# A change to a kernel

A Trainium2 kernel in raw Bass. Each change is traced through the code before it is run; then its result is given, and at the end why.

## The inputs

The reference program's inputs, by name, type and shape:

~~~text
L0_attn_hidden: float32 [4, 1024, 256]
L0_attn_Wq: float32 [256, 256]
L0_attn_Wk: float32 [256, 256]
L0_attn_Wv: float32 [256, 256]
L0_attn_Wo: float32 [256, 256]
L0_ffn_gate_w: float32 [8, 256]
L0_ffn_lb_bias: float32 [8]
L0_ffn_expert_gate_w: float32 [8, 128, 256]
L0_ffn_expert_up_w: float32 [8, 128, 256]
L0_ffn_expert_down_w: float32 [8, 256, 128]
L0_ffn_shared_gate_w: float32 [256, 256]
L0_ffn_shared_up_w: float32 [256, 256]
L0_ffn_shared_down_w: float32 [256, 256]
~~~

## The kernel

This version passes the check below. Parts that the changes do not touch are left out, as marked.

~~~python
from contextlib import ExitStack
import concourse.bass as bass
from concourse import mybir
F32 = mybir.dt.float32
F32R = mybir.dt.float32r
I32 = mybir.dt.int32
BF16 = mybir.dt.bfloat16
ALU = mybir.AluOpType
ACT = mybir.ActivationFunctionType
AX = mybir.AxisListType
P = 128
D = 256
KT = D // P
H, HD = 16, 16
WIN = 64
GT = 256
TPG = GT // P
BPG = GT // WIN
HPT = P // HD
QH = HPT // 2
E = 8
EI = 128
MASKED = -1.0e30
EPS = 1e-5
K = 2
ZR = D + 2
def expert_tiles(T):
    return -(-((K * T + E * (P - 1)) // P) // 8) * 8
def constants(T):
    at, c = {}, 0
    for name, n in (("token", T // P), ("before", P), ("region", E), ("expert", E), ("lower", E * E),
                    ("upto", E * E), ("tile_rows", T // P), ("tile", expert_tiles(T)), ("choice", K), ("odd", 1), ("quad", HPT // 2)):
        at[name] = (c, n)
        c += n
    return at, c
def layer(nc, x, wqkvo, wgate, bias, wffn, identity, consts, out):
    T = x.shape[0]
    NT = T // P
    NG = T // GT
    GPB = 1024 // GT
    XC = 8
    NS = wffn.shape[1] - E
    NTS = expert_tiles(T)
    REGION = T + P
    GA = 7
    NW = E + NS
    at, NCONST = constants(T)
    with ExitStack() as ctx:
        def sb(name, shape, dt=F32):
            return ctx.enter_context(nc.sbuf_tensor(name, shape, dt))
        def sem(name):
            return ctx.enter_context(nc.semaphore(name))
        def f(ap):
            return ap.bitcast(F32)
# ... lines 55 to 68 left out
        rmax = sb("rmax", [P, 2, P])
        negm = sb("negm", [32, 2, 32])
        negs = sb("negs", [2 * 32, 2, 32], F32R)
        rden = sb("rden", [P, KT, WIN])
        odd_head = sb("odd_head", [P, WIN], I32)
# ... lines 74 to 93 left out
        before = sb("before", [P, P], BF16)
# ... lines 95 to 100 left out
        seen = sb("seen", [P, E], BF16)
# ... lines 102 to 114 left out
        ps = ctx.enter_context(nc.psum_tensor("ps", [P, 8, 512], F32))
        S = [ps[:, 2 * i:2 * i + 2, :] for i in range(2)]
# ... lines 117 to 128 left out
        def const(name):
            return cst[:, at[name][0]:at[name][0] + at[name][1]]
# ... lines 131 to 136 left out
        PV, RT, BANK_A, BANK_B = 4, 5, 6, 7
# ... lines 138 to 160 left out
        s_S, s_R, s_RT = sem("scores_in_psum"), sem("block_maxima"), sem("maxima_transposed")
        s_nm, s_nh, s_nl = sem("neg_max"), sem("neg_max_hi"), sem("neg_max_lo")
        s_mr = [sem("mrow_loaded_0"), sem("mrow_loaded_1")]
        s_M, s_P = sem("scores_shifted"), sem("probs_ready")
        s_pv, s_own, s_rd, s_o = sem("pv_in_psum"), sem("own_heads"), sem("denominators"), sem("o_ready")
        s_oTh, s_oTl = sem("oT_hi"), sem("oT_lo")
        s_wo, s_x2 = sem("attention_out_in_psum"), sem("x2_ready")
        s_zTp, s_zTh, s_zTl = sem("zT_in_psum"), sem("zT_hi"), sem("zT_lo")
# ... lines 169 to 189 left out
        z_slots = nc.dram_tensor("z_slots", (E * REGION + P, ZR), F32, kind="Internal").ap()
        y_rows = nc.dram_tensor("y_rows", (K * T, D), F32, kind="Internal").ap()
        zT_dram = nc.dram_tensor("zT_scratch", (NG, P, 2 * KT * GT), F32, kind="Internal").ap()
        def wait_apart(eng, s, value):
            if not isinstance(value, int):
                value = eng.to_reg(value)
                eng.wait_ge(s_w, 16)
            eng.wait_ge(s, value)
        def after(eng, s, value):
            if not isinstance(value, int) or value > 0:
                eng.wait_ge(s, value)
        def weights_at(w):
            return (w + E) % NW
        def weights_in(g):
            return {2: (0, 1), 3: (2, 3), NG - 4: (4, 5), NG - 3: (6, 7), NG - 2: (8, 9)}.get(g, ())
# ... lines 205 to 214 left out
        def sweep_tiles(eng, tile, begin=None):
            def eight(q, first, last):
                if begin:
                    begin(q)
                for m in range(8):
                    tile(q, m, first, last)
            eight(0, True, False)
            with eng.Fori(1, NTS // 8 - 1) as q:
                eight(q, False, False)
            eight(NTS // 8 - 1, False, True)
        def later(q, m, d):
            return 8 * q + m + d, 2 * q + (m + d) // 4, (m + d) % 4
        XPC = NT // XC
        with nc.Block() as block:
            @block.sync
            def _(eng):
# ... lines 231 to 238 left out
                def load_x(i):
                    eng.dma_start(xs[:, i * XPC:(i + 1) * XPC, :],
                                  xv[:, i * XPC:(i + 1) * XPC, :]).then_inc(s_x[i], 16)
                for i in range(1, XC):
                    load_x(i)
                def load_weights(w):
                    after(eng, s_wFl, w - 1)
                    eng.dma_start(wraw_of[:, w % 2, :], wffn[:, weights_at(w), :]).then_inc(s_wf[w % 2], 16)
                load_weights(0)
                load_weights(1)
                def load_mrow(b, pb):
                    for t, s in ((0, s_nh), (1, s_nl)):
                        eng.wait_ge(s, b + 1)
                        eng.dma_start(f(mrow[t:t + 65:64, pb, :]).rearrange("m (a c) -> m a c", c=32),
                                      f(negs[32 * t:32 * t + 32, pb, :])).then_inc(s_mr[pb], 16)
                def store_zt(G):
                    eng.wait_ge(s_zTl, G + 1)
                    eng.wait_ge(s_zTh, G + 1)
                    dst = zT_dram[G] if isinstance(G, int) else zT_dram[bass.ds(G, 1), :, :].rearrange("o p c -> p (o c)")
                    eng.dma_start(dst, f(zT[:, :, :, :]).rearrange("p a k c -> p (a k c)")).then_inc(s_zst, 16)
                def step(g, place, par, old, ahead):
                    for n in range(BPG):
                        if ahead or n < BPG - 1:
                            load_mrow(BPG * g + n + 1, (n + 1) % 2)
                        if n == 3 and isinstance(g, int) and g >= 2:
                            for w in weights_in(NG - 4 if g == 3 else g + 1):
                                load_weights(w)
                        if n == 2 and old >= 2:
                            store_zt(g - 2)
                def prologue():
                    eng.wait_ge(s_pad, 1)
                    load_mrow(0, 0)
                def epilogue():
                    eng.wait_ge(s_S, BPG * NG)
                    eng.wait_ge(s_zst, 32)
                    for g in range(2):
                        eng.dma_start(f(qy[:, g, :, :, :]).rearrange("p a k c -> p (a k c)"), zT_dram[g]).then_inc(s_zt[g], 16)
                    store_zt(NG - 2)
                    store_zt(NG - 1)
                    eng.wait_ge(s_zst, 16 * NG)
# ... lines 279 to 289 left out
                def rows_of(q):
                    eng.load(row_regs, tile_row[0:1, bass.ds(8 * q, 8)])
                def load_rows(q8, m8, first, last):
                    t, q, m = later(q8, m8, 0)
                    row = eng.snap(row_regs[m8], min_val=0, max_val=E * REGION)
                    read = (t - 3, 2 * (t - 3)) if isinstance(t, int) else (eng.to_reg(t - 3), eng.to_reg(2 * (t - 3)))
                    after(eng, s_T, read[0])
                    after(eng, s_df, read[1])
                    eng.dma_start(zin[:, m, :], z_slots[bass.ds(row, P), :]).then_inc(s_zin[m], 16)
# ... lines 299 to 301 left out
                def load_experts_rows(g, par):
                    for j in range(K):
                        eng.dma_start(ya[par][:, j, :, :], yv[:, j, bass.ds(TPG * g, TPG), :]).then_inc(s_ya[par], 16)
# ... lines 305 to 308 left out
                def store_out(g, m, more):
                    eng.wait_ge(s_cb, g + 1)
                    eng.dma_start(ov[:, bass.ds(TPG * g, TPG), :], xs[:, bass.ds(TPG * g, TPG), :]).then_inc(s_out, 16)
                    if more:
                        load_experts_rows(g + 4, m)
# ... lines 314 to 317 left out
                    store_out(NG - 4 + m, m, False)
                eng.wait_ge(s_out, 16 * NG)
            @block.gpsimd
            def _(eng):
                count = [0]
                def chain(ins):
                    count[0] += 1
                    ins.then_inc(s_pool, 1)
                    eng.wait_ge(s_pool, count[0])
                chain(eng.memset(mhalf[:, :], -0.5))
                chain(eng.memset(epsb[:, :], EPS))
                def rstd_of(which, value):
                    eng.wait_ge(s_st[which], TPG * value)
                    eng.tensor_tensor(rstd[:, which, :], mv[:, which, :, 1], epsb[:, :], ALU.add).then_inc(s_ve[which], 1)
                    eng.wait_ge(s_ve[which], value)
                    eng.tensor_tensor(rstd[:, which, :], rstd[:, which, :], mhalf[:, :], ALU.pow).then_inc(s_rs[which], 1)
                rstd_of(0, 1)
                eng.memset(f(mrow[:, :, :]), 0.0).then_inc(s_pad, 1)
                rstd_of(0, 2)
                eng.memset(rmax[:, :, :], 0.0).then_inc(s_pad, 1)
                chain(eng.memset(onesf[:, :], 1.0))
                chain(eng.memset(maskf[:, :], 0.0))
                for lo in (0, 64):
                    for c, q, base in ((0, 1, -1), (64, -1, 0)):
                        sl = maskf[lo:lo + 64, c:c + 64]
                        chain(eng.affine_select(out=sl, in_=sl, compare_op=ALU.is_ge, fill=MASKED, base=base,
                                                pattern=[[q, WIN]], channel_multiplier=-q))
                chain(eng.tensor_copy(window_mask[:, :], maskf[:, :]))
                chain(eng.memset(maskf[:, 0:64], MASKED))
                chain(eng.tensor_copy(mask_first[:, :], maskf[:, :]))
                eng.wait_ge(s_id, 16)
                eng.wait_ge(s_const, 48)
                chain(eng.tensor_copy(identb[:, :], identf[:, :]))
                chain(eng.tensor_copy(before[:, :], const("before")))
                chain(eng.tensor_copy(odd_head[:, :], const("odd").to_broadcast([P, WIN])))
                chain(eng.memset(onesb[:, :], 1.0))
                chain(eng.memset(seen[:, :], 0.0))
                chain(eng.memset(fill[:, 0:D], 0.0))
                chain(eng.memset(fill[:, D:D + 1], 1.0 * K * T))
                chain(eng.memset(fill[:, D + 1:D + 2], -1.0))
                eng.memset(f(ones2[:, :]), 1.0).then_inc(s_setup, 1)
                eng.wait_ge(s_setup, 1)
                def scatter(G, par):
                    wait_apart(eng, s_ix, G + 1)
                    for t in range(TPG):
                        for j in range(K):
                            eng.indirect_dma_start(z_slots, bass.IndirectOffsetOnAxis(ap=slot[:, par, j, t:t + 1], axis=0),
                                                   z[:, par, t, :], None, bounds_check=E * REGION - 1,
                                                   oob_is_err=False).then_inc(s_sc, 16)
                def oT_lo(G, par):
                    eng.wait_ge(s_oTh, G + 1)
                    eng.tensor_tensor(oT[:, 1, :, :, :].rearrange("p c b q -> p c (b q)"), o[:, par, :, :],
                                      f(oT[:, 0, :, :, :]).rearrange("p c b q -> p c (b q)"),
                                      ALU.subtract).then_inc(s_oTl, 1)
                def step(g, place, par, old, ahead):
                    if old:
                        oT_lo(g - 1, 1 - par)
                    if ahead == 2:
                        rstd_of(0, g + 3)
                    if old == 3:
                        scatter(g - 3, 1 - par)
                    if old:
                        rstd_of(1, g)
                    if isinstance(g, int):
                        for w in weights_in(g):
                            eng.wait_ge(s_wFh, w + 1)
                            eng.tensor_tensor(wF[1][:, weights_at(w), :], wraw_of[:, w % 2, :],
                                              f(wF[0][:, weights_at(w), :]), ALU.subtract).then_inc(s_wFl, 1)
                def prologue():
                    pass
                def epilogue():
                    oT_lo(NG - 1, 1)
                    scatter(NG - 3, 1)
                    rstd_of(1, NG)
                    scatter(NG - 2, 0)
                    scatter(NG - 1, 1)
                sweep(eng, step, prologue, epilogue)
                def rows_out(q8, m8, first, last):
                    t, q, m = later(q8, m8, 0)
                    wait_apart(eng, s_y1, t + 1)
                    wait_apart(eng, s_ds, t + 1)
                    eng.indirect_dma_start(y_rows, bass.IndirectOffsetOnAxis(ap=dest[:, m:m + 1], axis=0),
                                           yo[:, m, :], None, bounds_check=K * T - 1, oob_is_err=False
                                           ).then_inc(s_ysc[m], 16)
                sweep_tiles(eng, rows_out)
                def combine(q, m):
                    wait_apart(eng, s_ya[m], 16 * K * (q + 1))
                    eng.tensor_tensor(ya[m][:, 0, :, :], ya[m][:, 0, :, :], ya[m][:, 1, :, :], ALU.add).then_inc(s_yy, 1)
                with eng.Fori(0, NG // 4) as q:
                    for m in range(4):
                        combine(q, m)
            @block.tensor
            def _(eng):
                def product(out, lhsT, rhs, start, stop, skip=False):
                    for n, (a, b) in enumerate(((0, 0), (0, 1), (1, 0))):
                        mm = eng.matmul(out, lhsT(a), rhs(b), start=start and n == 0,
                                        stop=stop and n == 2, skip_group_check=skip)
                    return mm
                def bank(n):
                    return ps[:, n, :].rearrange("p (a c) -> p a c", a=2)
                def transposes(src, out_bank, s_done):
                    for k in range(KT):
                        for t in range(TPG):
                            mm = eng.transpose(bank(out_bank)[:, k, t * P:(t + 1) * P],
                                               src[:, t, k * P:(k + 1) * P], identf[:, :])
                    mm.then_inc(s_done, 1)
                def yT_of(G):
                    eng.wait_ge(s_yz[0], TPG * (G + 1))
                    transposes(y, BANK_A, s_yTp)
                def q_of(G):
                    eng.wait_ge(s_yTl, G + 1)
                    for m in range(KT):
                        for k in range(KT):
                            mm = product(bank(BANK_A)[:, m, :], lambda a: wA[:, a, 0, k, m * P:(m + 1) * P],
                                         lambda b: yT[:, b, k, :], k == 0, k == KT - 1)
                    mm.then_inc(s_qp, 1)
                def k_of(G, to=BANK_A):
                    if to == BANK_A:
                        eng.wait_ge(s_bd, G + 1)
# ... lines 437 to 442 left out
                def v_of(G, read=s_k):
                    eng.wait_ge(read, G + 1)
                    for t in range(TPG):
                        for k in range(KT):
                            mm = product(bank(BANK_A)[:, t, :], lambda a: yT[:, a, k, t * P:(t + 1) * P],
                                         lambda b: wA[:, b, 2, k, :], k == 0, k == KT - 1)
                    mm.then_inc(s_vp, 1)
# ... lines 450 to 462 left out
                def maxima_T(b, n):
                    eng.wait_ge(s_R, b + 1)
                    if n is not None:
                        eng.wait_ge(s_nm, b)
                    eng.transpose(ps[:, RT, 0:P], rmax[:, (n or 0) % 2, :], identf[:, :]).then_inc(s_RT, 1)
                def shift_of(b, g, n):
                    eng.wait_ge(s_mr[n % 2], 32 * (2 * g + n // 2 + 1))
                    for c in range(2):
                        mm = eng.matmul(S[n % 2][:, c, :], ones2[64 * c:64 * c + 64, :], mrow[64 * c:64 * c + 64, n % 2, :],
                                        start=False, stop=True, skip_group_check=True)
                    mm.then_inc(s_M, 1)
# ... lines 474 to 495 left out
                def zT_of(G, par):
                    eng.wait_ge(s_x2, TPG * (G + 1))
                    eng.wait_ge(s_yz[1], TPG * (G + 1))
                    transposes(z[:, par], BANK_B, s_zTp)
# ... lines 500 to 508 left out
                def places_of(G):
# ... lines 510 to 516 left out
                    eng.matmul(out[1], onesb[:, :], seen[:, :], start=False, stop=True).then_inc(s_cum, 1)
                def step(g, place, par, old, ahead):
                    for n in range(BPG):
                        b = BPG * g + n
                        n2, par2 = (n + 1) % BPG, par if n < BPG - 1 else 1 - par
                        if ahead or n < BPG - 1:
                            if n == BPG - 1:
                                eng.wait_ge(s_bd, g + 2)
                                eng.wait_ge(s_k, g + 2)
                                eng.wait_ge(s_halo, g + 1)
                            if old or n:
                                eng.wait_ge(s_P, b)
                            first = n == BPG - 1 and place == GPB - 1
                            scores_of(b + 1, par2, n2, mask_first if first else window_mask)
                        if n == 1:
                            eng.wait_ge(s_v, g + 1)
                        if old or n:
                            pv_of(b - 1, 1 - par if n == 0 else par, (n - 1) % BPG, old or n > 1)
                        if n == 2 and old == 3:
                            eng.wait_ge(s_ix, g - 2)
                        if ahead or n < BPG - 1:
                            maxima_T(b + 1, n2)
                        shift_of(b, g, n)
                        if n == 0:
                            if ahead:
                                q_of(g + 1)
                        if n == 1:
                            if ahead:
                                k_of(g + 1)
                            if old:
                                wo_of(g - 1)
                            if old == 3:
                                eng.wait_ge(s_nm, b + 2)
                                places_of(g - 3)
                        if n == 2:
                            if ahead:
                                v_of(g + 1)
                            if old >= 2:
                                eng.wait_ge(s_x2, TPG * g)
                                logits_of(g - 2)
                        if n == 3:
                            if ahead == 2:
                                eng.wait_ge(s_v, g + 2)
                                yT_of(g + 2)
                            if old:
                                if old >= 2:
                                    eng.wait_ge(s_lg, g - 1)
                                zT_of(g - 1, 1 - par)
                def prologue():
                    eng.wait_ge(s_id, 16)
                    yT_of(0)
                    eng.wait_ge(s_wAl, 1)
                    q_of(0)
                    k_of(0, BANK_B)
                    eng.wait_ge(s_wAl, 2)
                    v_of(0, s_bd)
                    eng.wait_ge(s_v, 1)
                    yT_of(1)
                    eng.wait_ge(s_setup, 1)
                    eng.wait_ge(s_pad, 2)
                    eng.wait_ge(s_bd, 1)
                    eng.wait_ge(s_k, 1)
                    scores_of(0, 0, 0, mask_first)
                    maxima_T(0, None)
# ... lines 581 to 599 left out
                def epilogue():
                    eng.wait_ge(s_nm, BPG * NG)
                    places_of(NG - 3)
                    pv_of(BPG * NG - 1, 1, BPG - 1, True)
                    eng.wait_ge(s_wFl, NW)
                    gate_up(0)
                    gate_up(1)
                    wo_of(NG - 1)
                    down(0)
                    eng.wait_ge(s_x2, TPG * NG)
                    logits_of(NG - 2)
                    gate_up(2)
                    eng.wait_ge(s_lg, NG - 1)
                    zT_of(NG - 1, 1)
                    eng.wait_ge(s_ix, NG - 2)
                    places_of(NG - 2)
                    down(1)
                    gate_up(3)
                    logits_of(NG - 1)
                    down(2)
                    gate_up(4)
                    eng.wait_ge(s_ix, NG - 1)
                    places_of(NG - 1)
                    down(3)
                    gate_up(5)
                    eng.wait_ge(s_ix, NG)
                    eng.matmul(ps[:, RT, 288:288 + E], onesb[:, :], seen[:, :], start=True, stop=True).then_inc(s_cnt, 1)
# ... lines 627 to 634 left out
                def experts_of(first, half):
                    eng.load(expert_regs[4 * half:4 * half + 4], tile_ei[0:1, bass.ds(first, 4)])
                def weights(e, a, c0, c1):
                    return wF[a][:, bass.ds(e, 1), c0:c1].rearrange("p o c -> p (o c)")
                def rows_T(t, q, m):
                    eng.wait_ge(s_zin[m], 16 * (q + 1))
                    after(eng, s_zl, t - 1)
                    for k in range(KT):
                        mm = eng.transpose(ps[:, 4 + m % 2, k * P:(k + 1) * P], zin[:, m, k * P:(k + 1) * P], identf[:, :])
                    mm.then_inc(s_T, 1)
# ... lines 645 to 652 left out
                def hidden_T(t, q, m):
                    eng.wait_ge(s_h1, t + 1)
                    if isinstance(t, int) and t == 1:
                        eng.wait_ge(s_tw, 1)
                    after(eng, s_hTl, t - 1)
                    eng.transpose(ps[:, 6 + m % 2, 0:P], h1[:, m % 2, 1, :], identf[:, :]).then_inc(s_hT, 1)
# ... lines 659 to 672 left out
                        experts_of(8 * q + 4, 1)
                    if m == 5 and not last:
                        experts_of(8 * q + 8, 0)
                    hidden_T(*later(q, m, 0))
                    if not (first and m == 0):
                        tile_down(*later(q, m, -1), m + 7)
                rows_T(0, 0, 0)
                rows_T(1, 0, 1)
                down(NS * GA - 2)
                experts_of(0, 0)
                tile_gate_up(0, 0, 0, 0)
                down(NS * GA - 1)
                eng.wait_ge(s_hf, NS * GA)
                sweep_tiles(eng, tile)
                eng.wait_ge(s_h1, NTS)
                gate_up(NS * GA)
                tile_down(NTS - 1, NTS // 4 - 1, 3, 7)
                eng.wait_ge(s_y1, NTS)
                for i in range(NS * GA, NS * NG):
                    if i + 1 < NS * NG:
                        gate_up(i + 1)
                    down(i)
            @block.scalar
            def _(eng):
                def flat(ap):
                    return ap.rearrange("p a k c -> p (a k c)")
                def hi_of(dst, src_bank, s_in, s_out, G):
                    eng.wait_ge(s_in, G + 1)
                    eng.copy(dst, ps[:, src_bank, :].rearrange("p (a c) -> p a c", a=2)).then_inc(s_out, 1)
                def v_copy(G, par):
                    if isinstance(G, int) and G == 0:
                        eng.wait_ge(s_v1, 2)
                    eng.wait_ge(s_vp, G + 1)
                    src = ps[:, BANK_A, :].rearrange("p (t c) -> p t c", t=TPG)
                    eng.copy(vt[:, par, :, :], src)
                    eng.copy(vm[64:P, par, :, :], src[0:64])
                    eng.copy(vm[0:64, par, 1, :], src[64:P, 0])
                    eng.copy(vm[0:64, 1 - par, 0, :], src[64:P, 1]).then_inc(s_v, 1)
                def q_by_heads(G, par):
                    eng.wait_ge(s_qp, G + 1)
                    for h in range(QH):
                        copied = eng.activation(bd[:, par, :, :, h, :],
                                                ps[:, BANK_A, :].rearrange("p (m n q) -> p m n q", m=KT, n=BPG),
                                                ACT.Copy, scale=const("quad")[:, h:h + 1])
                    copied.then_inc(s_bd, 1)
                def k_copy(G, par, at=BANK_A):
                    eng.wait_ge(s_kp, G + 1)
                    eng.copy(kT[:, par, :, 1:BPG + 1, :].rearrange("p k b c -> p k (b c)"),
                             ps[:, at, :].rearrange("p (a c) -> p a c", a=2)).then_inc(s_k, 1)
                def exp_of(b, n, first):
                    eng.wait_ge(s_M, b + 1)
                    if not (first and n < 2):
                        eng.wait_ge(s_pv, b - 1)
                    eng.activation(probs[:, n % 2, :], S[n % 2].rearrange("p a c -> p (a c)"), ACT.Exp,
                                   scale=HD ** -0.5).then_inc(s_P, 1)
                def oT_hi(G, par):
                    eng.wait_ge(s_o, BPG * (G + 1))
                    after(eng, s_wo, G)
                    eng.copy(oT[:, 0, :, :, :].rearrange("p c b q -> p c (b q)"), o[:, par, :, :]).then_inc(s_oTh, 1)
                def zT_hi(G, stored):
                    if stored:
                        eng.wait_ge(s_zst, 16 * G)
                    hi_of(zT[:, 0, :, :], BANK_B, s_zTp, s_zTh, G)
                def step(g, place, par, old, ahead):
                    for n in range(BPG):
                        if old == 0 and n == 0:
                            eng.wait_ge(s_wAl, 2)
                        exp_of(BPG * g + n, n, old == 0)
                        if n == 0 and ahead:
                            q_by_heads(g + 1, 1 - par)
                        if n == 0 and old:
                            oT_hi(g - 1, 1 - par)
                        if n == 1 and ahead:
                            eng.wait_ge(s_k, g + 1)
                            eng.copy(kT[:, 1 - par, :, 0, :], kT[:, par, :, BPG, :]).then_inc(s_halo, 1)
                            k_copy(g + 1, 1 - par)
                        if n == 2 and ahead:
                            v_copy(g + 1, 1 - par)
                        if n in (1, 2) and isinstance(g, int):
                            for w in weights_in(g)[n - 1:n]:
                                eng.wait_ge(s_wf[w % 2], 16 * (w // 2 + 1))
                                eng.copy(wF[0][:, weights_at(w), :], wraw_of[:, w % 2, :]).then_inc(s_wFh, 1)
                        if n == 3 and ahead == 2:
                            hi_of(yT[:, 0, :, :], BANK_A, s_yTp, s_yTh, g + 2)
                        if n == 3 and old:
                            zT_hi(g - 1, old >= 2)
                def prologue():
                    for h in range(2):
                        eng.wait_ge((s_w, s_w2)[h], 16)
                        eng.copy(wA[:, 0, 2 * h:2 * h + 2, :, :].rearrange("p w k c -> p (w k c)"),
                                 wraw[:, h * 1024:(h + 1) * 1024]).then_inc(s_wA, 1)
                        if h == 0:
                            hi_of(yT[:, 0, :, :], BANK_A, s_yTp, s_yTh, 0)
                    eng.wait_ge(s_const, 48)
                    q_by_heads(0, 0)
                    k_copy(0, 0, BANK_B)
                    v_copy(0, 0)
                    hi_of(yT[:, 0, :, :], BANK_A, s_yTp, s_yTh, 1)
                def silu_of(i):
                    eng.wait_ge(s_gu, i + 1)
                    after(eng, s_hf, i - 1)
                    eng.activation(sg[:, i % NS, :], ps[:, i % NS, 0:GT], ACT.Silu).then_inc(s_sg, 1)
                def hidden_hi_of(i):
                    eng.wait_ge(s_hf, i + 1)
                    after(eng, s_yd, i - 1)
                    eng.copy(hh[:, i % NS, 0, :], hf[:, i % NS, :]).then_inc(s_hh, 1)
                    g = i // NS
                    if i % NS == NS - 1:
                        later_groups = [n for n in range(g + 1, NG) if zt_order[n] == zt_order[g]][:1]
                        for n in later_groups:
                            eng.dma_start(f(zt_of[n][0]), zT_dram[n].rearrange("p (a k c) -> p a k c", a=2, k=KT)
                                          ).then_inc(zt_of[n][1], 16)
                def epilogue():
                    silu_of(0)
                    oT_hi(NG - 1, 1)
                    hidden_hi_of(0)
                    silu_of(1)
                    hidden_hi_of(1)
                    silu_of(2)
                    zT_hi(NG - 1, True)
                    hidden_hi_of(2)
                sweep(eng, step, prologue, epilogue)
                def rows_hi(t, q, m):
                    eng.wait_ge(s_T, t + 1)
                    after(eng, s_g1, t - 1)
                    eng.copy(z1[:, m % 2, 0, :], ps[:, 4 + m % 2, 0:D]).then_inc(s_zh, 1)
                for i in range(3, NS * GA):
                    silu_of(i)
                    if i == NS * GA - 1:
                        rows_hi(0, 0, 0)
                        rows_hi(1, 0, 1)
                    hidden_hi_of(i)
                    if i == 4:
                        eng.wait_ge(s_rk, 10 * NG)
                        eng.activation(esc, logits[:, :, :], ACT.Sigmoid).then_inc(s_esc, 1)
                eng.wait_ge(s_wo, NG)
                for n in range(2, 5):
                    g = GA + n
                    eng.dma_start(f(zt_of[g][0]), zT_dram[g].rearrange("p (a k c) -> p a k c", a=2, k=KT)
                                  ).then_inc(zt_of[g][1], 16)
                def silu(t, q, m):
                    eng.wait_ge(s_g1, t + 1)
                    after(eng, s_h1, t - 1)
                    eng.activation(h1[:, m % 2, 0, :], ps[:, m % 2, 0:P], ACT.Silu).then_inc(s_s1, 1)
                def hidden_hi(t, q, m):
                    eng.wait_ge(s_hT, t + 1)
                    after(eng, s_d1, t - 1)
                    eng.copy(hT[:, m % 2, 0, :], ps[:, 6 + m % 2, 0:P]).then_inc(s_hTh, 1)
                def scaled(t, q, m):
                    eng.wait_ge(s_d1, t + 1)
                    after(eng, s_ysc[m], 16 * q)
                    w = tile_w[:, t:t + 1] if isinstance(t, int) else tile_w[:, bass.ds(t, 1)]
                    eng.activation(yo[:, m, :], ps[:, 2 + m % 2, 0:D], ACT.Copy, scale=w).then_inc(s_y1, 1)
                def tile(q, m, first, last):
                    if not (last and m >= 6):
                        rows_hi(*later(q, m, 2))
                    if not (last and m == 7):
                        silu(*later(q, m, 1))
                    hidden_hi(*later(q, m, 0))
                    if not (first and m == 0):
                        scaled(*later(q, m, -1))
                silu(0, 0, 0)
                eng.wait_ge(s_tw, 1)
                sweep_tiles(eng, tile)
                scaled(NTS - 1, NTS // 4 - 1, 3)
                for i in range(NS * GA, NS * NG):
                    silu_of(i)
                    hidden_hi_of(i)
            @block.vector
            def _(eng):
                def lo_of(dst, hi, src_bank, s_in, s_out, G):
                    eng.wait_ge(s_in, G + 1)
                    eng.tensor_tensor(dst, ps[:, src_bank, :].rearrange("p (a c) -> p a c", a=2), f(hi),
                                      ALU.subtract).then_inc(s_out, 1)
                def statistics(which, G):
                    for t in range(TPG):
                        eng.bn_stats(stats[:, which, t, :], xs[:, bass.ds(TPG * G + t, 1), :].rearrange("p o d -> p (o d)")
                                     ).then_inc(s_bn[which], 1)
                    for t in range(TPG):
                        wait_apart(eng, s_bn[which], TPG * G + t + 1)
                        eng.bn_aggr(mv[:, which, t, :], stats[:, which, t, :]).then_inc(s_st[which], 1)
                def normalise(which, G, par=0, sent=False):
                    if which == 1 and sent:
                        eng.wait_ge(s_sc, 64 * (G - 1))
                    eng.wait_ge(s_rs[which], G + 1)
                    for t in range(TPG):
                        eng.tensor_scalar((y, z[:, par])[which][:, t, 0:D],
                                          xs[:, bass.ds(TPG * G + t, 1), :].rearrange("p o d -> p (o d)"),
                                          mv[:, which, t, 0:1], rstd[:, which, t:t + 1], ALU.subtract, ALU.mult
                                          ).then_inc(s_yz[which], 1)
                    if which == 1:
                        eng.tensor_copy(z[:, par, :, D], cst[:, bass.ds(TPG * G, TPG)]).then_inc(s_tok, 1)
                def maxima(b, n):
                    eng.wait_ge(s_S, b + 1)
                    eng.tensor_reduce(rmax[:, n % 2, 0:32], S[n % 2].rearrange("p a (c q) -> p (a c) q", q=32), AX.X,
                                      ALU.max, apply_transpose=True).then_inc(s_R, 1)
                def neg_max(b, n):
                    eng.wait_ge(s_RT, b + 1)
                    eng.tensor_reduce(negm[:, n % 2, :], ps[0:32, RT, 0:P].rearrange("p (g q) -> p q g", g=4), AX.X,
                                      ALU.max, negate=True).then_inc(s_nm, 1)
                    eng.wait_ge(s_nm, b + 1)
                    eng.tensor_copy(negs[0:32, n % 2, :], negm[:, n % 2, :]).then_inc(s_nh, 1)
                    eng.wait_ge(s_nh, b + 1)
                    eng.tensor_tensor(negs[32:64, n % 2, :], negm[:, n % 2, :], f(negs[0:32, n % 2, :]),
                                      ALU.subtract).then_inc(s_nl, 1)
                def o_of(b, par, n):
                    wait_apart(eng, s_pv, b + 1)
                    eng.copy_predicated(pv_both[:, :, 0, :], odd_head[:, :].unsqueeze(1).to_broadcast([P, 2 * KT, WIN]),
                                        pv_both[:, :, 1, :]).then_inc(s_own, 1)
                    eng.wait_ge(s_own, b + 1)
                    eng.reciprocal(rden[:, :, :], pv[:, 1, :, 0, :]).then_inc(s_rd, 1)
                    eng.wait_ge(s_rd, b + 1)
                    eng.tensor_tensor(o[:, par, :, WIN * n:WIN * (n + 1)], pv[:, 0, :, 0, :], rden[:, :, :],
                                      ALU.mult).then_inc(s_o, 1)
                def residual(G):
                    eng.wait_ge(s_wo, G + 1)
                    for t in range(TPG):
                        xt = xs[:, bass.ds(TPG * G + t, 1), :].rearrange("p o d -> p (o d)")
                        eng.tensor_tensor(xt, xt, ps[:, BANK_B, t * D:(t + 1) * D], ALU.add).then_inc(s_x2, 1)
                    wait_apart(eng, s_x2, TPG * (G + 1))
                def logits_add(G):
                    eng.wait_ge(s_lgp, G + 1)
                    eng.tensor_reduce(logits[:, bass.ds(TPG * G, TPG), :],
                                      ps[:, BANK_B, 0:32].rearrange("p (t a e) -> p t e a", t=2, a=2), AX.X,
                                      ALU.add).then_inc(s_lg, 1)
                def link(ins, value):
                    ins.then_inc(s_rk, 1)
                    eng.wait_ge(s_rk, value)
                def comparisons(G):
                    lg = logits[:, bass.ds(TPG * G, TPG), :]
                    other = lg.unsqueeze(2).to_broadcast([P, TPG, E, E])
                    own = lg.unsqueeze(3).to_broadcast([P, TPG, E, E])
                    lower = const("lower").rearrange("p (e f) -> p e f", e=E).unsqueeze(1).to_broadcast([P, TPG, E, E])
                    eng.wait_ge(s_lg, G + 1)
                    link(eng.tensor_tensor(lg, lg, biasb[:, :].unsqueeze(1).to_broadcast([P, TPG, E]), ALU.add), 10 * G + 1)
                    eng.tensor_tensor(cmp_gt[:, :, :, :], other, own, ALU.is_gt).then_inc(s_rk, 1)
                    link(eng.tensor_tensor(cmp_eq[:, :, :, :], other, own, ALU.is_equal), 10 * G + 3)
                    link(eng.tensor_tensor(cmp_eq[:, :, :, :], cmp_eq[:, :, :, :], lower, ALU.mult), 10 * G + 4)
                def ranks(G):
                    link(eng.tensor_tensor(cmp_gt[:, :, :, :], cmp_gt[:, :, :, :], cmp_eq[:, :, :, :], ALU.add), 10 * G + 5)
                    link(eng.tensor_reduce(rank[:, :, :], cmp_gt[:, :, :, :], AX.X, ALU.add), 10 * G + 6)
                    eng.tensor_scalar(sel[:, bass.ds(TPG * G, TPG), :], rank[:, :, :], 1.0 * K, None,
                                      ALU.is_lt).then_inc(s_rk, 1)
                    eng.tensor_tensor(chosen[:, :, :, :], rank[:, :, :].unsqueeze(1).to_broadcast([P, K, TPG, E]),
                                      const("choice").unsqueeze(2).unsqueeze(3).to_broadcast([P, K, TPG, E]),
                                      ALU.is_equal).then_inc(s_rk, 1)
                def first_expert(G, par):
                    eng.wait_ge(s_rk, 10 * G + 8)
                    link(eng.tensor_tensor(cmp_gt[:, :, 0, :], chosen[:, 0, :, :],
                                           const("expert").unsqueeze(1).to_broadcast([P, TPG, E]), ALU.mult), 10 * G + 9)
                    link(eng.tensor_reduce(z[:, par, :, D + 1], cmp_gt[:, :, 0, :], AX.X, ALU.add), 10 * G + 10)
                def routing(G, par):
                    comparisons(G)
                    ranks(G)
                    first_expert(G, par)
                def places(G, par):
                    eng.wait_ge(s_cum, G + 1)
                    eng.tensor_tensor(slots[:, :, :], ps[:, RT, 256:256 + TPG * E].rearrange("p (t e) -> p t e", e=E),
                                      const("region").unsqueeze(1).to_broadcast([P, TPG, E]), ALU.add).then_inc(s_sl, 1)
                    eng.tensor_tensor(seen[:, :], seen[:, :], sel[:, bass.ds(TPG * G, 1), :].rearrange("p o e -> p (o e)"),
                                      ALU.add).then_inc(s_sl, 1)
                    eng.wait_ge(s_sl, 5 * G + 2)
                    eng.tensor_tensor(slot_of[:, :, :, :], slots[:, :, :].unsqueeze(1).to_broadcast([P, K, TPG, E]),
                                      chosen[:, :, :, :], ALU.mult).then_inc(s_sl, 1)
                    eng.tensor_tensor(seen[:, :], seen[:, :], sel[:, bass.ds(TPG * G + 1, 1), :].rearrange("p o e -> p (o e)"),
                                      ALU.add).then_inc(s_sl, 1)
                    eng.wait_ge(s_sl, 5 * G + 4)
                    eng.tensor_reduce(slot_f[:, :, :], slot_of[:, :, :, :], AX.X, ALU.add).then_inc(s_sl, 1)
                    eng.wait_ge(s_sl, 5 * G + 5)
                    eng.tensor_copy(slot[:, par, :, :], slot_f[:, :, :]).then_inc(s_ix, 1)
                def step(g, place, par, old, ahead):
                    for n in range(BPG):
                        b = BPG * g + n
                        n2 = (n + 1) % BPG
                        if n == 2 and old == 3:
                            places(g - 3, 1 - par)
                        if ahead or n < BPG - 1:
                            maxima(b + 1, n2)
                        if n == 0 and old == 3:
                            comparisons(g - 3)
                        if n == 1 and old == 3:
                            ranks(g - 3)
                        if n == 3 and old:
                            normalise(1, g - 1, 1 - par, old == 3)
                        if ahead or n < BPG - 1:
                            neg_max(b + 1, n2)
                        if n == 1 and old == 3:
                            first_expert(g - 3, 1 - par)
                        if n == BPG - 1 and ahead == 0:
                            routing(NG - 3, 1)
                        if old or n:
                            o_of(b - 1, par if n else 1 - par, (n - 1) % BPG)
                        if n == 2 and old:
                            residual(g - 1)
                        if n == 0:
                            if ahead == 2:
                                for c in (1,) if old == 0 else range(2, XC) if old == 2 else ():
                                    eng.wait_ge(s_x[c], 16)
                                statistics(0, g + 2)
                        if n == 1:
                            if ahead == 2:
                                normalise(0, g + 2)
                        if n == 2:
                            if old:
                                statistics(1, g - 1)
                            if old >= 2:
                                logits_add(g - 2)
                        if n == 3:
                            if ahead == 2:
                                lo_of(yT[:, 1, :, :], yT[:, 0, :, :], BANK_A, s_yTh, s_yTl, g + 2)
                            if old:
                                lo_of(zT[:, 1, :, :], zT[:, 0, :, :], BANK_B, s_zTh, s_zTl, g - 1)
                def prologue():
                    eng.memset(vm[:, :, :, :], 0.0).then_inc(s_v1, 1)
                    eng.memset(kT[:, 0, :, 0, :], 0.0).then_inc(s_v1, 1)
                    eng.wait_ge(s_x[0], 16)
                    statistics(0, 0)
                    normalise(0, 0)
                    def weights_lo(h):
                        eng.wait_ge(s_wA, h + 1)
                        eng.tensor_tensor(wA[:, 1, 2 * h:2 * h + 2, :, :].rearrange("p w k c -> p (w k c)"),
                                          wraw[:, h * 1024:(h + 1) * 1024],
                                          f(wA[:, 0, 2 * h:2 * h + 2, :, :]).rearrange("p w k c -> p (w k c)"),
                                          ALU.subtract).then_inc(s_wAl, 1)
                    weights_lo(0)
                    lo_of(yT[:, 1, :, :], yT[:, 0, :, :], BANK_A, s_yTh, s_yTl, 0)
                    statistics(0, 1)
                    weights_lo(1)
                    normalise(0, 1)
                    lo_of(yT[:, 1, :, :], yT[:, 0, :, :], BANK_A, s_yTh, s_yTl, 1)
                    eng.wait_ge(s_const, 48)
                    eng.memset(f(wG[:, 1, :, 1, :]), 0.0).then_inc(s_wG, 1)
                    eng.tensor_copy(wG[:, 0, :, 0, :], graw[:, :, :]).then_inc(s_wG, 1)
                    eng.tensor_copy(wG[:, 1, :, 0, :], graw[:, :, :]).then_inc(s_wG, 1)
                    eng.wait_ge(s_wG, 3)
                    eng.tensor_tensor(wG[:, 0, :, 1, :], graw[:, :, :], f(wG[:, 0, :, 0, :]), ALU.subtract).then_inc(s_wG, 1)
                    eng.wait_ge(s_pad, 2)
                    maxima(0, 0)
                    neg_max(0, 0)
                def hidden_of(i):
                    eng.wait_ge(s_sg, i + 1)
                    after(eng, s_hl, i - 1)
                    e = i % NS
                    eng.tensor_tensor(hf[:, e, :], sg[:, e, :], ps[:, e, GT:2 * GT], ALU.mult).then_inc(s_hf, 1)
                def accumulate(i):
                    g, e = i // NS, i % NS
                    eng.wait_ge(s_yd, i + 1)
                    after(eng, s_acc, i)
                    xg = xs[:, TPG * g:TPG * (g + 1), :].rearrange("p t d -> p (t d)")
                    eng.tensor_tensor(xg, xg, ps[:, 2 + e, :], ALU.add).then_inc(s_acc, 1)
                def hidden_lo_of(i):
                    e = i % NS
                    eng.wait_ge(s_hh, i + 1)
                    eng.tensor_tensor(hh[:, e, 1, :], hf[:, e, :], f(hh[:, e, 0, :]), ALU.subtract).then_inc(s_hl, 1)
                def epilogue():
                    places(NG - 3, 1)
                    o_of(BPG * NG - 1, 1, BPG - 1)
                    hidden_of(0)
                    hidden_lo_of(0)
                    hidden_of(1)
                    residual(NG - 1)
                    statistics(1, NG - 1)
                    accumulate(0)
                    logits_add(NG - 2)
                    hidden_lo_of(1)
                    hidden_of(2)
                    normalise(1, NG - 1, 1, True)
                    routing(NG - 2, 0)
                    lo_of(zT[:, 1, :, :], zT[:, 0, :, :], BANK_B, s_zTh, s_zTl, NG - 1)
                    places(NG - 2, 0)
                    accumulate(1)
                    hidden_lo_of(2)
                    hidden_of(3)
                    logits_add(NG - 1)
                    routing(NG - 1, 1)
                    accumulate(2)
                    hidden_lo_of(3)
                    hidden_of(4)
                    places(NG - 1, 1)
                sweep(eng, step, prologue, epilogue)
                count = [0]
                def link(ins):
                    count[0] += 1
                    ins.then_inc(s_rt, 1)
                    eng.wait_ge(s_rt, count[0])
                tokens, tiles, tiles_end, mean_w = (counts[:, i, :] for i in range(4))
                def over_tiles(ap):
                    return ap.unsqueeze(1).to_broadcast([P, NTS, E])
                def count_tiles():
# ... lines 1062 to 1071 left out
                def tile_table():
                    link(eng.tensor_tensor(table[0], const("tile").unsqueeze(2).to_broadcast([P, NTS, E]),
                                           over_tiles(tiles_end), ALU.is_ge))
                    link(eng.tensor_reduce(tile_e[:, :], table[0], AX.X, ALU.add))
                    link(eng.tensor_tensor(table[0], table[0], over_tiles(tiles), ALU.mult))
                    link(eng.tensor_reduce(tile_w[:, :], table[0], AX.X, ALU.add))
                def tile_places():
                    link(eng.tensor_tensor(tile_w[:, :], const("tile"), tile_w[:, :], ALU.subtract))
                    link(eng.tensor_scalar(table[0][:, :, 0], tile_e[:, :], 1.0 * REGION, None, ALU.mult))
                    link(eng.tensor_scalar(tile_w[:, :], tile_w[:, :], 1.0 * P, None, ALU.mult))
# ... lines 1082 to 1086 left out
                def token_weights():
                    eng.wait_ge(s_esc, 1)
                    link(eng.tensor_tensor(esc, esc, sel[:, :, :], ALU.mult))
                    link(eng.tensor_reduce(token_sum, esc, AX.X, ALU.add))
                def weight_sums():
                    link(eng.tensor_scalar(token_sum, token_sum, 1e-8, None, ALU.add))
                    link(eng.reciprocal(token_sum, token_sum))
                    link(eng.tensor_tensor(esc, esc, token_sum.unsqueeze(2).to_broadcast([P, NT, E]), ALU.mult))
                    eng.tensor_reduce(wsum, esc.rearrange("p t e -> p e t"), AX.X, ALU.add).then_inc(s_cs, 1)
                def mean_weights():
                    eng.wait_ge(s_tot, 1)
                    link(eng.tensor_scalar(mean_w, tokens, 1.0, None, ALU.max))
                    link(eng.reciprocal(mean_w, mean_w))
                    link(eng.tensor_tensor(mean_w, mean_w, ps[:, BANK_B, 0:E], ALU.mult))
                def tile_weights():
                    link(eng.tensor_tensor(table[1], tile_e[:, :].unsqueeze(2).to_broadcast([P, NTS, E]),
                                           over_tiles(const("expert")), ALU.is_equal))
                    link(eng.tensor_tensor(table[1], table[1], over_tiles(mean_w), ALU.mult))
                    eng.tensor_reduce(tile_w[:, :], table[1], AX.X, ALU.add).then_inc(s_tw, 1)
                between = {4: count_tiles, 5: tile_table, 6: tile_places, 7: token_weights, 8: weight_sums, 9: mean_weights,
                           10: tile_weights}
                def rows_lo(t, q, m):
                    eng.wait_ge(s_zh, t + 1)
                    eng.tensor_tensor(z1[:, m % 2, 1, :], ps[:, 4 + m % 2, 0:D], f(z1[:, m % 2, 0, :]),
                                      ALU.subtract).then_inc(s_zl, 1)
                def destinations(t, q, m):
                    eng.wait_ge(s_zin[m], 16 * (q + 1))
# ... lines 1114 to 1131 left out
                def hidden(t, q, m):
                    eng.wait_ge(s_s1, t + 1)
                    after(eng, s_hT, t - 1)
                    eng.tensor_tensor(h1[:, m % 2, 1, :], h1[:, m % 2, 0, :], ps[:, m % 2, P:2 * P], ALU.mult).then_inc(s_h1, 1)
                def hidden_lo(t, q, m):
                    eng.wait_ge(s_hTh, t + 1)
                    eng.tensor_tensor(hT[:, m % 2, 1, :], ps[:, 6 + m % 2, 0:P], f(hT[:, m % 2, 0, :]),
                                      ALU.subtract).then_inc(s_hTl, 1)
                def destinations_int(t, q, m):
                    eng.wait_ge(s_df, 2 * t + 2)
                    after(eng, s_ysc[m], 16 * q)
                    eng.tensor_copy(dest[:, m:m + 1], dest_f[:, m:m + 1]).then_inc(s_ds, 1)
# ... lines 1144 to 1154 left out
                def combined(g):
                    eng.wait_ge(s_yy, g + 1)
                    eng.wait_ge(s_acc, NS * (max(g, GA - 1) + 1))
                    eng.tensor_tensor(xs[:, TPG * g:TPG * (g + 1), :], xs[:, TPG * g:TPG * (g + 1), :],
                                      ya[g % 4][:, 0, :, :], ALU.add).then_inc(s_cb, 1)
# ... lines 1160 to 1170 left out
def kernel(**inputs):
# ... lines 1172 to 1175 left out
    def transposed(w):
        return w.T.reshape(KT, P, w.shape[0]).transpose(1, 0, 2)
# ... lines 1178 to 1183 left out
    def expert(gate, up, down):
        return np.concatenate([np.stack([transposed(gate), transposed(up)], 2).reshape(P, -1), down.T], 1)
# ... lines 1186 to 1190 left out
    T = x.shape[0] * x.shape[1]
# ... lines 1192 to 1205 left out
    at, n = constants(T)
# ... lines 1207 to 1220 left out
    args = [nc.dram_tensor(k, v.shape, my.dt.from_np(v.dtype), kind="ExternalInput").ap() for k, v in arrays.items()]
    args.append(nc.dram_tensor("out", arrays["x"].shape, my.dt.float32, kind="ExternalOutput").ap())
# ... lines 1223 to 1226 left out
~~~

## The check

Each version is built for the chip and then run in the instruction-level simulator with its race detector on. The run must end, and the outputs must be finite and agree with the reference within bounds. A version can fail by a data race, a semaphore race, a deadlock, NaN or inf, wrong values, a read of memory that it has not written, or a refusal by the build. The simulator fills memory that was never written with NaN and refuses most reads of bytes that still belong to an earlier tile.

## Change 1, to the kernel above

~~~diff
--- before.py
+++ after.py
@@ -719,6 +719,9 @@
                     eng.wait_ge(s_kp, G + 1)
                     eng.copy(kT[:, par, :, 1:BPG + 1, :].rearrange("p k b c -> p k (b c)"),
                              ps[:, at, :].rearrange("p (a c) -> p a c", a=2)).then_inc(s_k, 1)
+                def neg_max_hi(b, n):
+                    eng.wait_ge(s_nm, b + 1)
+                    eng.copy(negs[0:32, n % 2, :], negm[:, n % 2, :]).then_inc(s_nh, 1)
                 def exp_of(b, n, first):
                     eng.wait_ge(s_M, b + 1)
                     if not (first and n < 2):
@@ -738,6 +741,8 @@
                         if old == 0 and n == 0:
                             eng.wait_ge(s_wAl, 2)
                         exp_of(BPG * g + n, n, old == 0)
+                        if ahead or n < BPG - 1:
+                            neg_max_hi(BPG * g + n + 1, n + 1)
                         if n == 0 and ahead:
                             q_by_heads(g + 1, 1 - par)
                         if n == 0 and old:
@@ -768,6 +773,7 @@
                     k_copy(0, 0, BANK_B)
                     v_copy(0, 0)
                     hi_of(yT[:, 0, :, :], BANK_A, s_yTp, s_yTh, 1)
+                    neg_max_hi(0, 0)
                 def silu_of(i):
                     eng.wait_ge(s_gu, i + 1)
                     after(eng, s_hf, i - 1)
@@ -870,8 +876,7 @@
                     eng.wait_ge(s_RT, b + 1)
                     eng.tensor_reduce(negm[:, n % 2, :], ps[0:32, RT, 0:P].rearrange("p (g q) -> p q g", g=4), AX.X,
                                       ALU.max, negate=True).then_inc(s_nm, 1)
-                    eng.wait_ge(s_nm, b + 1)
-                    eng.tensor_copy(negs[0:32, n % 2, :], negm[:, n % 2, :]).then_inc(s_nh, 1)
+                def neg_max_lo(b, n):
                     eng.wait_ge(s_nh, b + 1)
                     eng.tensor_tensor(negs[32:64, n % 2, :], negm[:, n % 2, :], f(negs[0:32, n % 2, :]),
                                       ALU.subtract).then_inc(s_nl, 1)
@@ -962,6 +967,8 @@
                             routing(NG - 3, 1)
                         if old or n:
                             o_of(b - 1, par if n else 1 - par, (n - 1) % BPG)
+                        if ahead or n < BPG - 1:
+                            neg_max_lo(b + 1, n2)
                         if n == 2 and old:
                             residual(g - 1)
                         if n == 0:
@@ -1009,6 +1016,7 @@
                     eng.wait_ge(s_pad, 2)
                     maxima(0, 0)
                     neg_max(0, 0)
+                    neg_max_lo(0, 0)
                 def hidden_of(i):
                     eng.wait_ge(s_sg, i + 1)
                     after(eng, s_hl, i - 1)
~~~

### Trace

1. The diff, hunk by hunk.
 - Scalar gains `neg_max_hi`: waits `s_nm`, copies `negm[:, n % 2, :]` to `negs[0:32, n % 2, :]`, increments `s_nh`.
 - Scalar `step` calls it after `exp_of(b)` for block b+1, slot argument n+1.
 - Scalar `prologue` calls it last, for block 0.
 - Vector `neg_max` loses its `s_nm` wait and the copy; the rest becomes `neg_max_lo`, waiting `s_nh`.
 - Vector `step` calls `neg_max_lo(b + 1, n2)` after `o_of`.
 - Vector `prologue` calls `neg_max_lo(0, 0)`.

2. Slots and counts. Scalar passes n+1 = 1, 2, 3, 4, giving slots 1, 0, 1, 0. Vector passes n2 = 1, 2, 3, 0, giving the same slots. The guards are identical. The prologue gives `s_nh` = 1; group 0 raises it to 5; the last group adds three, ending at 4·NG. Scalar is now the only incrementer. Sync waits `s_nh >= b + 1`, the same value as before.

3. Legality. The source is fp32 SBUF on partitions 0-31, the destination F32R SBUF on 0-31. Scalar already makes F32R high parts, as in `hi_of`. The low part is `negm` minus the stored high part, so the split holds. Both inputs of the subtraction start at partition 0, so no pair crosses quadrants.

4. Does the low part lose its same-engine ordering on `negm`? The Trainium skill's Vector page warns that its DRAIN does not make such a read safe. The removed wait was `eng.wait_ge(s_nm, b + 1)` on vector. Now vector waits `s_nh >= b + 1`, which only scalar raises, after its own `s_nm >= b + 1`. For b = 0: reduce completes (`s_nm` 1), copy completes (`s_nh` 1), subtraction starts. The order is transitive.

5. Can `negm` be overwritten before scalar reads it? Slot 1 is written for block 1, then block 3. Before the reduce of block 3 vector has passed `neg_max_lo(1)`, hence `s_nh >= 2`. The subtraction of block 1 raises `s_nl`; sync loads block 1, PE's `shift_of(1)` waits `s_mr[1]`, and `exp_of(1)` follows. `s_P >= 2` gates the scores of block 3, whose `s_S` gates vector's maxima. Both readers precede.

6. Can scalar overwrite `negs` under the row load? Copy b+1 reuses the slot of block b-1. It follows `exp_of(b)`, which waited `s_M >= b + 1`. PE had run `shift_of(b - 1)` after the full pair of increments: 32 for blocks 0 and 1, 64 for 2 and 3. Both loads of b-1 have landed. The mrow slot is safe too, since the shift of b-1 has been completed before `s_nh` admits the next load. The vector's low write waits on that same `s_nh`.

7. Is there a cycle in a middle block b? Scalar waits `s_nm >= b + 2`. Vector's `neg_max(b + 1)` needs `s_RT` b+2, from PE's transpose, issued before `shift_of(b)`. Scores b+1 need `s_P >= b`, already given. Vector reaches `neg_max_lo(b + 1)` after `o_of(b - 1)`, whose printed wait is `s_pv >= b`; PE calls `pv_of(b - 1)` before that transpose. Vector's wait then needs `exp_of(b)`, which needs `shift_of(b)` and thus low part b, made one trip earlier. No loop forms.

8. Could scalar, held earlier, starve another wait?
 - n=0: `oT_hi(g - 1)` needs `s_o` 4g, raised by `o_of(4g - 1)` before `neg_max_lo(4g + 1)`.
 - n=3: PE needs `s_bd`, `s_k` and `s_halo`, produced at scalar n=0 and n=1. Vector's normalise needs gpsimd's rstd, fed by statistics at n=2.
 - n=3: yT and zT high parts come after the new copy, but vector's `lo_of` calls come after `neg_max` and `neg_max_lo`.
 - n=1: PE's `s_nm >= b + 2` precedes places, and vector's `neg_max` does not wait on those places.
 - Weights: sync loads them at n=3 of the preceding printed step, after a row load whose `s_nh` scalar raised in that trip.

9. First and last trips. Scalar's block-0 copy follows its second yT high part, so vector's corresponding `lo_of` can finish before `maxima(0, 0)`. PE's block-0 scores need `s_bd`, `s_k`, `s_setup` and `s_pad`, all produced earlier. At ahead = 0, n = 3 every guard skips; PE's epilogue wait `s_nm >= 4·NG` is met exactly.

10. Bodies of `sweep`, `scores_of` and `pv_of` are partly or wholly omitted, so their hidden waits are not judged. In the RT bank the maxima transpose and vector's `neg_max` keep their order through `s_RT` and `s_nm`.

11. The riskiest new access is scalar's read of `negm` against vector's rewrite two blocks later. It closes on `eng.wait_ge(s_nh, b + 1)` in `neg_max_lo`. No printed line gives a failure, so a pass is forecast; the remaining risk lies in the unseen bodies.

Verdict before the run: it passes the check (chance of passing: 91 in 100).

### Result

The version passed the check. It also gave the right result on a Trainium2 chip.

## Why change 1 passed

A near version failed with a data race:

~~~text
RaceCondition: Serialization hazard (Pool instruction with Q7 core 0 writing SBUF partitions 32-47 then Pool instruction with Q7 core 2 writing SBUF partitions 32-47): the earlier instruction is Pool instruction #35 and engine Pool is only synchronized with Pool instructions through #34 when the current instruction issues; two Q7 cores both reading, or both writing, the same 16 SBUF partitions at the same time can corrupt data and hang the Pool engine (seen on trn2 hardware). Make the Pool engine wait for the earlier instruction's completion before it issues the current one.
Earlier instruction:
[cut]
~~~

From that version to this one (the hunks that bear on the fault; 6 others are left out):

~~~diff
--- before.py
+++ after.py
@@ -365,10 +365,4 @@
                                                    z[:, par, t, :], None, bounds_check=E * REGION - 1,
                                                    oob_is_err=False).then_inc(s_sc, 16)
-                def neg_max_split(b, n):
-                    eng.wait_ge(s_nm, b + 1)
-                    eng.tensor_copy(negs[0:32, n % 2, :], negm[:, n % 2, :]).then_inc(s_nh, 1)
-                    wait_apart(eng, s_nh, b + 1)
-                    eng.tensor_tensor(negs[32:64, n % 2, :], negm[:, n % 2, :], f(negs[0:32, n % 2, :]),
-                                      ALU.subtract).then_inc(s_nl, 1)
                 def oT_lo(G, par):
                     eng.wait_ge(s_oTh, G + 1)
@@ -377,15 +371,12 @@
                                       ALU.subtract).then_inc(s_oTl, 1)
                 def step(g, place, par, old, ahead):
-                    for n in range(BPG):
-                        if n == 1 and old:
-                            oT_lo(g - 1, 1 - par)
-                        if ahead or n < BPG - 1:
-                            neg_max_split(BPG * g + n + 1, (n + 1) % 2)
-                        if n == 0 and ahead == 2:
-                            rstd_of(0, g + 3)
-                        if n == 2 and old == 3:
-                            scatter(g - 3, 1 - par)
-                        if n == 2 and old:
-                            rstd_of(1, g)
+                    if old:
+                        oT_lo(g - 1, 1 - par)
+                    if ahead == 2:
+                        rstd_of(0, g + 3)
+                    if old == 3:
+                        scatter(g - 3, 1 - par)
+                    if old:
+                        rstd_of(1, g)
                     if isinstance(g, int):
                         for w in weights_in(g):
@@ -880,4 +877,8 @@
                     eng.tensor_reduce(negm[:, n % 2, :], ps[0:32, RT, 0:P].rearrange("p (g q) -> p q g", g=4), AX.X,
                                       ALU.max, negate=True).then_inc(s_nm, 1)
+                def neg_max_lo(b, n):
+                    eng.wait_ge(s_nh, b + 1)
+                    eng.tensor_tensor(negs[32:64, n % 2, :], negm[:, n % 2, :], f(negs[0:32, n % 2, :]),
+                                      ALU.subtract).then_inc(s_nl, 1)
                 def o_of(b, par, n):
                     wait_apart(eng, s_pv, b + 1)
~~~

Moving the high copy to Scalar puts three engines on `negm` and `negs`. It holds because each hand-over has a semaphore. `neg_max_hi` waits `s_nm >= b + 1`, and `neg_max_lo` waits `s_nh >= b + 1`, which only that copy raises. This replaces Vector's removed self-wait, since its DRAIN does not order a read after a write (skill page). Reuse two blocks later is held by `s_M` for Scalar's write. For the reduce it is held by the printed `s_P` wait before `scores_of`, then by `s_S`.

The near version did the split on Pool. There `negs[32:64, n % 2, :]` starts at partition 32, so Q7 core 0 writes 32-47, and it only raised `s_nl`, on which Pool never waited. A following Pool instruction that starts at partition 0 and also writes partitions 32-47 puts core 2 on them. The message names #35 with Pool synchronized through #34. Likely #35 is a subtraction, #34 its copy (covered by the `s_nh` wait), and the later one the `rstd` write in `rstd_of(0, g + 3)`, whose `s_st` wait does not cover `s_nl`. The rule comes from the message.

Here the subtraction stays on Vector, in `neg_max_lo`, and Pool's `step` has no write starting at partition 32. Pool's printed writes starting at 64, on `maskf`, are chained.

The trace in hindsight. The forecast was right. Steps 4 to 7 decided it: the `s_nh` hand-over, reuse of both slots, and no cycle. Step 8 is false in part: "sync loads them at n=3 of the preceding printed step". Weights 0 and 1, used at g = 2, are loaded up front by `load_weights(0)` and `load_weights(1)`; only the later pairs come at n = 3. The conclusion is unharmed. Steps 5 and 7 lean on `scores_of` and `pv_of`, and step 10 admits that these and `sweep` are unseen; the pass settles those doubts for the simulator, and the separate chip run gave the right result.

To carry over. When one half of a two-part write moves to another engine, check that each reader of both buffers is ordered after the write it reads, and each later overwrite after those readers, directly or through a chain of semaphores. If the write goes to Pool with a start partition other than 0, also check for a wait or an explicit drain on Pool between it and an instruction in which a different core writes the same 16 partitions.
